# A change to a kernel

A Trainium2 kernel in raw Bass. Each change is traced through the code before it is run; then its result is given, and at the end why.

## The inputs

The reference program's inputs, by name, type and shape:

~~~text
x: float32 [8, 112, 256]
ctx_512: float32 [8, 375, 128]
L0_attn_Wih_q: float32 [1024, 256]
L0_attn_Whh_q: float32 [1024, 256]
L0_attn_b_q: float32 [1024]
L0_attn_Wih_k: float32 [1024, 256]
L0_attn_Whh_k: float32 [1024, 256]
L0_attn_b_k: float32 [1024]
L0_attn_Wq1: float32 [64, 256]
L0_attn_bq1: float32 [64]
L0_attn_Wq2: float32 [1024, 64]
L0_attn_bq2: float32 [1024]
L0_attn_Wk1: float32 [64, 256]
L0_attn_bk1: float32 [64]
L0_attn_Wk2: float32 [256, 64]
L0_attn_bk2: float32 [256]
L0_attn_Wv: float32 [256, 256]
L0_attn_bv: float32 [256]
L0_attn_Wo: float32 [256, 1024]
L0_xattn_Wq: float32 [256, 256]
L0_xattn_bq: float32 [256]
L0_xattn_Wk: float32 [128, 256]
L0_xattn_bk: float32 [256]
L0_xattn_Wv: float32 [128, 256]
L0_xattn_bv: float32 [256]
L0_ffn_w_gate: int32 [768, 256]
L0_ffn_w_up: int32 [768, 256]
L0_ffn_w_down: int32 [256, 768]
L1_attn_Wq: float32 [256, 256]
L1_attn_bq: float32 [256]
L1_attn_Wk: float32 [256, 256]
L1_attn_bk: float32 [256]
L1_attn_Wv: float32 [256, 256]
L1_attn_bv: float32 [256]
L1_attn_Wo: float32 [256, 256]
L1_attn_bo: float32 [256]
L1_xattn_Wq: float32 [256, 256]
L1_xattn_bq: float32 [256]
L1_xattn_Wk: float32 [128, 256]
L1_xattn_bk: float32 [256]
L1_xattn_Wv: float32 [128, 256]
L1_xattn_bv: float32 [256]
L1_xattn_Wo: float32 [256, 256]
L1_xattn_bo: float32 [256]
L1_ffn_gate_w: float32 [9, 256]
L1_ffn_dyn_gate_w: float32 [8, 128, 256]
L1_ffn_dyn_up_w: float32 [8, 128, 256]
L1_ffn_dyn_down_w: float32 [8, 256, 128]
L1_ffn_sh_gate_w: float32 [1, 512, 256]
L1_ffn_sh_up_w: float32 [1, 512, 256]
L1_ffn_sh_down_w: float32 [1, 256, 512]
L2_attn_Wq: float32 [256, 1024]
L2_attn_Wk: float32 [256, 512]
L2_attn_Wv: float32 [256, 512]
L2_attn_Wo: float32 [1024, 256]
L2_xattn_ln1_g: float32 [256]
L2_xattn_ln1_b: float32 [256]
L2_xattn_ln2_g: float32 [256]
L2_xattn_ln2_b: float32 [256]
L2_xattn_a1_wq: float32 [16, 256, 32]
L2_xattn_a1_wk: float32 [16, 256, 32]
L2_xattn_a1_wv: float32 [16, 256, 32]
L2_xattn_a1_li1_w: float32 [512, 256]
L2_xattn_a1_li1_b: float32 [256]
L2_xattn_a1_lnx_g: float32 [256]
L2_xattn_a1_lnx_b: float32 [256]
L2_xattn_a1_lny_g: float32 [256]
L2_xattn_a1_lny_b: float32 [256]
L2_xattn_a1_ln3_g: float32 [256]
L2_xattn_a1_ln3_b: float32 [256]
L2_xattn_a1_li2_w: float32 [256, 1024]
L2_xattn_a1_li2_b: float32 [1024]
L2_xattn_a1_li3_w: float32 [1024, 256]
L2_xattn_a1_li3_b: float32 [256]
L2_xattn_a2_wq: float32 [16, 256, 32]
L2_xattn_a2_wk: float32 [16, 128, 32]
L2_xattn_a2_wv: float32 [16, 128, 32]
L2_xattn_a2_li1_w: float32 [512, 256]
L2_xattn_a2_li1_b: float32 [256]
L2_xattn_a2_lnx_g: float32 [256]
L2_xattn_a2_lnx_b: float32 [256]
L2_xattn_a2_lny_g: float32 [128]
L2_xattn_a2_lny_b: float32 [128]
L2_xattn_a2_ln3_g: float32 [256]
L2_xattn_a2_ln3_b: float32 [256]
L2_xattn_a2_li2_w: float32 [256, 1024]
L2_xattn_a2_li2_b: float32 [1024]
L2_xattn_a2_li3_w: float32 [1024, 256]
L2_xattn_a2_li3_b: float32 [256]
L2_ffn_w1_w: float32 [1024, 256]
L2_ffn_w1_s: float32 [1024]
L2_ffn_w2_w: float32 [1024, 256]
L2_ffn_w2_s: float32 [1024]
L2_ffn_h1_w: float32 [1024, 1024]
L2_ffn_h1_s: float32 [1024]
L2_ffn_h2_w: float32 [1024, 1024]
L2_ffn_h2_s: float32 [1024]
L2_ffn_w3_w: float32 [256, 1024]
L2_ffn_w3_s: float32 [256]
L3_attn_Wp: float32 [256, 40]
L3_attn_bp: float32 [40]
L3_attn_Wv: float32 [256, 256]
L3_attn_Wo: float32 [256, 256]
L3_xattn_Wq: float32 [256, 256]
L3_xattn_Wkv: float32 [512, 128]
L3_xattn_Wo: float32 [256, 256]
L3_ffn_gate_w: float32 [1024, 256]
L3_ffn_up_w: float32 [1024, 256]
L3_ffn_down_w: float32 [256, 1024]
L3_ffn_s_in: float32 [1]
L3_ffn_s_in_down: float32 [1]
~~~

## The kernel

This version passes the check below. Parts that the changes do not touch are left out, as marked.

~~~python
import numpy as np
import concourse.bass as bass
import concourse.mybir as mybir
from concourse.alu_op_type import AluOpType as ALU
F32 = mybir.dt.float32
BF16 = mybir.dt.bfloat16
I32 = mybir.dt.int32
ACT = mybir.ActivationFunctionType
AX = mybir.AxisListType.X
P = 128
B, S, D = 8, 112, 256
T = B * S
KD = D // P
CK, CD = 375, 128
CC = 3
CR = CK // CC
HALF = B // 2
HT = HALF * S
# ... lines 19 to 22 left out
    def __init__(self, nc, stack, name, step=1):
        self.sem = stack.enter_context(nc.semaphore(name))
        self.step, self.sent, self.base = step, 0, 0
    def up(self):
        self.sent += self.step
        return self.sem, self.step
    def __call__(self, n):
        return self.sem, self.base + n * self.step
    def now(self):
        return self.sem, self.sent
    def count(self):
        return (self.sent - self.base) // self.step
class Signals:
    def __init__(self, nc, stack):
        self.every = []
        def new(name):
            self.every.append(Signal(nc, stack, name))
            return self.every[-1]
        self.stage_done = new("stage_done")
        self.vstep = new("vstep")
# ... lines 43 to 50 left out
        self.q_ready = new("q_ready")
        self.qm_ready = new("qm_ready")
        self.k_full = new("k_full")
        self.k_ready = new("k_ready")
        self.v_full = new("v_full")
        self.v_ready = new("v_ready")
        self.sc_full = new("sc_full")
        self.masked = new("masked")
        self.nmax_ready = new("nmax_ready")
        self.exp_done = new("exp_done")
        self.pt_full = new("pt_full")
        self.pt_v = new("pt_v")
# ... lines 63 to 85 left out
        self.gates_sum = new("gates_sum")
        self.gates_in = new("gates_in")
        self.act_sig = new("act_sig")
        self.act_tanh = new("act_tanh")
        self.cell_ready = new("cell_ready")
        self.tc_ready = new("tc_ready")
        self.h_parts = new("h_parts")
        self.h_kept = new("h_kept")
# ... lines 94 to 110 left out
        self.agree_read = new("agree_read")
        self.wq_ready = new("wq_ready")
# ... lines 113 to 118 stand in the diff
    def rebase(self):
        for signal in self.every:
            signal.base = signal.sent
class Region:
    def __init__(self, mem, start, words):
        self.mem, self.start, self.at, self.end = mem, start, start, start + words
    def take(self, *dims, dt=F32, parts=P):
        n = int(np.prod(dims))
        words = n if dt in (F32, I32) else (n + 1) // 2
        a = self.mem[0:parts, self.at:self.at + words]
        self.at += words
        assert self.at <= self.end, (self.at, self.end)
        if dt is not F32:
            a = a.bitcast(dt)
        names = "abcde"[:len(dims)]
        if len(dims) > 1:
            a = a.rearrange(f"p ({' '.join(names)}) -> p {' '.join(names)}",
                            **{c: d for c, d in zip(names, dims)})
        return a
    def rest(self):
        return Region(self.mem, self.at, self.end - self.at)
def buffers(*regions):
    regions = [r.rest() for r in regions]
    def take(*dims, dt=F32, parts=P):
        n = int(np.prod(dims))
        n = n if dt is not BF16 else (n + 1) // 2
        for r in regions:
            if r.at + n <= r.end:
                return r.take(*dims, dt=dt, parts=parts)
        raise AssertionError(("no room for", dims))
    return take
class Core:
    def __init__(self, nc, stack, ins, layouts, out):
        self.nc, self.stack, self.ins, self.layouts, self.out = nc, stack, ins, layouts, out
# ... lines 153 to 155 left out
        mem = stack.enter_context(nc.sbuf_tensor("memory", [P, words], F32))
        ps = stack.enter_context(nc.psum_tensor("banks", [P, 8, 512], F32))
        self.mem, self.banks = mem, ps
        self.bank = lambda n, parts=P, cols=512: ps[0:parts, n, 0:cols]
# ... lines 160 to 166 left out
        self.A = Region(mem, whole.at, 22528)
        whole.at += 22528
        self.Bm = Region(mem, whole.at, 15360)
# ... lines 170 to 172 left out
        self.stats = self.small.take(16, parts=S)
        self.minus_half = self.small.take(1)
        self.stats4 = self.small.take(HALF, 12, parts=S)
        self.ctx = Signal(nc, stack, "ctx_landed", 16)
        self.s.every.append(self.ctx)
        self.bank_free = {}
        self.at = {}
        self.ring, self.ring_at = (), 0
    def load(self, pack, region):
# ... lines 182 to 185 left out
        for name, shape in self.layouts[pack]:
            arrays[name] = region.take(*shape, dt=dt)
        dst = self.mem[:, first:region.at]
        self.nc.sync.dma_start(dst if dt is F32 else dst.bitcast(dt), self.ins[pack]).then_inc(*landed.up())
        return arrays
    def fill(self, n, read):
        if n in self.bank_free:
            self.nc.tensor.wait_ge(*self.bank_free[n])
        self.bank_free[n] = read
    def next_bank(self, key, read):
        n = self.ring[self.ring_at % len(self.ring)]
        self.ring_at += 1
        self.fill(n, read)
        self.at[key] = n
        return n
    def project(self, out, weights, acts):
        n = len(weights)
        for i in range(n):
            ins = self.nc.tensor.matmul(out, weights[i], acts[i], start=i == 0, stop=i == n - 1)
        return ins
# ... lines 206 to 222 left out
class Slots:
    def __init__(self, pieces, gaps):
        self.pieces, self.gaps, self.i = pieces, gaps, 0
    def next(self):
        n, i, gaps = len(self.pieces), self.i, self.gaps
        self.i += 1
        assert self.i <= gaps, (self.i, gaps)
        return self.pieces[-(-n * i // gaps):-(-n * (i + 1) // gaps)]
def start(k):
    nc, s = k.nc, k.s
    SP, PE, A, V, G = nc.sync, nc.tensor, nc.scalar, nc.vector, nc.gpsimd
# ... lines 234 to 245 left out
    nc, s, V, st = k.nc, k.s, k.nc.vector, k.stats4
# ... lines 247 to 265 left out
    s, G, st = k.s, k.nc.gpsimd, k.stats4
# ... lines 267 to 270 left out
    s, PE = k.s, k.nc.tensor
# ... lines 272 to 280 left out
class Attention:
    H, nk, hd = 16, S, 16
# ... lines 283 to 285 left out
    share = 1.0
    near = False
    prologue, epilogue = (), ()
    out_tiles = KD
    key_step, v_bias, bo = 1, True, False
# ... lines 291 to 294 left out
        self.G = self.H // self.Q
# ... lines 296 to 305 left out
        self.P_both = [take(self.Q, self.nk, parts=S) for _ in range(2)]
# ... lines 307 to 312 left out
        for kind, i in self.prologue:
# ... lines 314 to 333 left out
        for kind, i in self.epilogue:
# ... lines 335 to 350 left out
    def wait_prologue(self, b):
        s, PE = self.s, self.nc.tensor
        PE.wait_ge(*s.qm_ready(b + 1))
        PE.wait_ge(*s.k_ready(self.k_pieces * (b + 1)))
# ... lines 355 to 373 left out
        k, s, PE = self.k, self.s, self.nc.tensor
        H, Q, G, C, nk, hd = self.H, self.Q, self.G, self.C, self.nk, self.hd
        k.ring, k.ring_at = self.ring, 0
        self.pe_begin()
        for step, b, i in self.order():
# ... lines 379 to 477 left out
    def wait_keys(self, b):
        self.nc.tensor.wait_ge(*self.s.xT_ready(b + 1))
    def key_source(self):
        return [self.xT[:, j, :] for j in range(KD)]
    def act(self):
        k, s, A = self.k, self.s, self.nc.scalar
        H, Q, G, C, nk = self.H, self.Q, self.G, self.C, self.nk
        self.act_begin()
        for step, b, i in self.order():
# ... lines 487 to 529 left out
    def dve(self):
        k, s, nc, V = self.k, self.s, self.nc, self.nc.vector
        H, Q, G, C, nk, hd = self.H, self.Q, self.G, self.C, self.nk, self.hd
        self.dve_begin()
        for step, b, i in self.order():
# ... lines 535 to 538 left out
                V.tensor_reduce(u["nmax"][:, n:n + 1], k.bank((b * H + n) % 3, S, nk), AX, ALU.max,
                                negate=True).then_inc(*s.nmax_ready.up())
# ... lines 541 to 561 left out
                V.tensor_reduce(u["nmax"][:, n:n + Q], src, AX, ALU.max, negate=True).then_inc(*s.nmax_ready.up())
# ... lines 563 to 638 left out
            elif step == "v":
                (at, rows), F = self.chunks[i], self.w_v.shape[2]
                V.wait_ge(*s.v_full(C * b + i + 1))
                bk = k.bank(k.at["v", b, i], rows, F)
# ... lines 643 to 648 left out
        s, V = self.s, self.nc.vector
# ... lines 650 to 658 left out
    def dve_value(self, u, i, rows, bk):
        s, V = self.s, self.nc.vector
        if self.v_bias is None:
            V.tensor_copy(u["v"][0:rows, i, :], bk).then_inc(*s.v_ready.up())
        else:
            V.tensor_tensor(u["v"][0:rows, i, :], bk, self.v_bias[0:rows, :], ALU.add).then_inc(*s.v_ready.up())
    def dve_finish(self, b, u, y):
        s, V, x = self.s, self.nc.vector, self.k.x[:, b, :]
# ... lines 667 to 673 left out
        s, V, st = self.s, self.nc.vector, self.k.stats
# ... lines 675 to 681 left out
        s, V, st = self.s, self.nc.vector, self.k.stats
        V.wait_ge(*s.rstd_ready(s.stat_ready.count()))
        return V.tensor_scalar(dst, src, st[:, 6:7], st[:, 9:10], ALU.subtract, ALU.mult)
    def dve_turned(self, pt):
        self.nc.vector.tensor_copy(self.xT, pt).then_inc(*self.s.xT_ready.up())
    def pool(self):
        k, s, G = self.k, self.s, self.nc.gpsimd
        self.pool_begin()
        norms = 0
        for step, b, i in self.order():
# ... lines 692 to 697 left out
            elif step == "qm":
                G.wait_ge(*s.q_ready(b + 1))
# ... lines 700 to 707 left out
    def pool_more(self, step, b, i, u):
        pass
class Tiled(Attention):
# ... lines 711 to 717 left out
        self.par = self.hd == 16
    def head(self, g, r):
        return 8 * (g // 2) + 2 * r + g % 2 if self.par else 4 * g + r
    def take_tiled(self, take, bufs):
        self.take_common(take, bufs)
        self.R, self.inv = take(self.tiles, S), take(self.H * self.hd, parts=S)
    def order(self):
        groups = [(b, g) for b in range(B) for g in range(4)]
# ... lines 726 to 755 stand in the diff
    def slot(self, u, g, r):
        rows = slice(32 * r, 32 * r + 32)
# ... lines 758 to 785 stand in the diff
        elif step == "values4":
            g, gi = i, 4 * b + i
            PT_sb = self.PT_both[gi % 2]
            t, m = divmod(g, 2) if self.par else (g, 0)
            if g == 0:
                PE.wait_ge(*s.v_ready(CC * (b + 1)))
                k.fill(6, s.oT_ready(b + 1))
            PE.wait_ge(*s.pt_v(2 * (gi + 1)))
            PE.wait_ge(*s.pt_a(gi + 1))
            for c in range(CC):
                for r in range(4):
# ... lines 797 to 800 left out
                    ins = PE.matmul(k.banks[32 * r:32 * r + 32, 6, t * S:(t + 1) * S], v,
                                    PT_sb[0:CR, c, r * S:(r + 1) * S], start=c == 0 and m == 0,
                                    stop=c == CC - 1 and (m == 1 or not self.par))
            ins.then_inc(*s.val_full.up())
        elif step == "inverse":
            PE.wait_ge(*s.inv_ready(b + 1))
            bank = k.next_bank(("inverse", b), s.r_ready(b + 1))
# ... lines 808 to 828 stand in the diff
                A.wait_ge(*s.val_full(gi - 1))
            A.copy(self.PT_both[gi % 2][0:CR, c, :], k.bank(4 + (CC * gi + c) % 2, CR, 4 * S)).then_inc(*s.pt_a.up())
        elif step == "inverse":
            A.wait_ge(*s.r_full(b + 1))
            if b:
                A.wait_ge(*s.oT_ready(b))
            A.copy(self.R.rearrange("p t s -> p (t s)"),
                   k.bank(k.at["inverse", b], P, self.tiles * S)).then_inc(*s.r_ready.up())
        else:
            super().act_more(step, b, i, u)
# ... lines 839 to 866 stand in the diff
    def __init__(self, k):
        self.k, self.nc, self.s = k, k.nc, k.s
        GT = self.GT
        self.w = k.load("l0a", k.A)
        k.after_pack = k.A.at
# ... lines 872 to 890 stand in the diff
        self.act()
        self.pool()
        self.k.close_stage()
    def pe(self):
        k, s, PE, GT, w, whh = self.k, self.s, self.nc.tensor, self.GT, self.w, self.whh
        for half in range(2):
            norm_half_pe(k, self.xn, half)
        PE.wait_ge(*k.landed["l0a"].now())
        for half in range(2):
            PE.wait_ge(*s.xT_ready(2 * half + 2))
            for n in range(2 * GT):
                l, g = divmod(n, GT)
                at = 2 * GT * half + n
                k.fill(at % 4, s.gates_sum(at + 1))
                k.project(k.bank(at % 4, P, HT), [w["wih"][:, l, j, g * P:(g + 1) * P] for j in range(KD)],
                          [k.xnT[:, j, half * HALF:(half + 1) * HALF, :] for j in range(KD)]).then_inc(*s.up_full.up())
        PE.wait_ge(*s.gates_sum(4 * GT))
        PE.wait_ge(*s.whh_a(4))
# ... lines 909 to 941 stand in the diff
            norm_half_pool(k, half)
        G.wait_ge(*k.landed["l0a_whh"].now())
        for l in range(2):
            G.wait_ge(*s.whh_a(2 * l + 1))
            G.tensor_tensor(self.raw[:, l], self.raw[:, l], self.whh[:, 0, l], ALU.subtract).then_inc(*s.whh_g.up())
            G.wait_ge(*s.whh_a(2 * l + 2))
            G.wait_ge(*s.whh_g(2 * l + 1))
# ... lines 949 to 956 stand in the diff
            norm_half_dve(k, half, k.x, self.xn, k.xnT[:, :, half * HALF:(half + 1) * HALF, :], half)
        V.wait_ge(*k.landed["l0a_bias"].now())
        for half in range(2):
            for n in range(2 * GT):
# ... lines 961 to 1009 stand in the diff
    out_tiles = 8
    k_pieces = 1
    prologue = (("hid", 0), ("hid", 1), ("queries", 0), ("queries", 1), ("keys", 0), ("v", 0))
    epilogue = (("oT", 0), ("oT", 1), ("y", 0))
# ... lines 1014 to 1017 left out
        self.w, self.bias, self.hs = lstm.w, lstm.bias, lstm.hs
        take = buffers(Region(k.mem, k.Bm.start, 5000), Region(k.mem, k.after_pack, k.A.start + 22528 - k.after_pack))
# ... lines 1020 to 1022 left out
        self.take_common(take, [dict(qm=take(8, 2, S), kT=take(4, S), v=take(1, D, parts=S)) for _ in range(2)])
        self.w_v, self.v_bias, self.w_out = self.w["wv"], self.bias["bv"], self.w["wo"]
# ... lines 1025 to 1028 left out
    def wait_prologue(self, b):
        s, PE = self.s, self.nc.tensor
        PE.wait_ge(*s.q_ready(2 * b + 2))
        PE.wait_ge(*s.k_ready(b + 1))
    def wait_keys(self, b):
        self.batch = b
    def key_source(self):
        return [self.k.xnT[:, j, self.batch, :] for j in range(KD)]
    def pe_more(self, step, b, i, u):
        k, s, PE, w = self.k, self.s, self.nc.tensor, self.w
        if step == "hid":
            bank = k.next_bank(("hid", b, i), s.hid_ready(2 * b + i + 1))
            k.project(k.bank(bank, 64, S), [w[("wq1", "wk1")[i]][:, j, :] for j in range(KD)],
                      [self.hs[:, i, j, b, :] for j in range(KD)]).then_inc(*s.hid_full.up())
# ... lines 1043 to 1058 left out
        k, s, V = self.k, self.s, self.nc.vector
# ... lines 1060 to 1066 left out
        k, s, V = self.k, self.s, self.nc.vector
# ... lines 1068 to 1084 left out
class CrossL0(Attention):
    H, nk, hd = 1, CK, D
    scale, qm, k_pieces = 1.0, None, KD
    prologue = (("stats", 0), ("xn", 0), ("xT", 0), ("k", 0), ("k", 1), ("v", 0), ("v", 1), ("v", 2), ("q", 0))
    epilogue = (("add", 0),)
# ... lines 1090 to 1092 left out
        take = buffers(k.work, k.extra, k.extra_b)
        self.xn, self.xT, self.ctx = take(D, parts=S), take(KD, S), take(CK)
        self.o = take(D, parts=S)
        self.take_common(take, [dict(q=take(KD, S), kT=take(KD, CK), v=take(CC, D)) for _ in range(2)])
        self.w_q, self.q_bias, self.w_k, self.k_bias = w["wq"], w["bq"], w["wk"], w["bk"]
        self.w_v, self.v_bias = w["wv"], w["bv"]
    def sp(self):
        k, s, SP = self.k, self.s, self.nc.sync
        for b in range(B):
            if b:
                SP.wait_ge(*s.v_ready(CC * b))
            SP.dma_start(self.ctx, k.ins["ctxT"][b]).then_inc(*k.ctx.up())
# ... lines 1105 to 1112 left out
    def wait_keys(self, b):
        self.nc.tensor.wait_ge(*self.k.ctx(b + 1))
    def key_source(self):
        return [self.ctx]
    def wait_prologue(self, b):
        s, PE = self.s, self.nc.tensor
        PE.wait_ge(*s.q_ready(b + 1))
        PE.wait_ge(*s.k_ready(KD * (b + 1)))
# ... lines 1121 to 1125 left out
        s, V, x = self.s, self.nc.vector, self.k.x[:, b, :]
        if step == "add":
            V.wait_ge(*s.o_ready(b + 1))
            V.tensor_tensor(x, x, self.o, ALU.add).then_inc(*s.x_ready.up())
# ... lines 1130 to 1143 stand in the diff
        self.k_bias, self.v_bias, self.bo = w.get("bk"), w.get("bv"), w.get("bo")
        self.parity = take(2)
        self.q_bias = take(2, KD) if "bq" in w else None
    def sp(self):
# ... lines 1148 to 1155 stand in the diff
        self.nc.scalar.wait_ge(*self.k.landed[self.pack].now())
    def dve_begin(self):
        k, s, V = self.k, self.s, self.nc.vector
        V.wait_ge(*k.landed[self.pack].now())
        V.tensor_reduce(self.parity, k.rows16.rearrange("p (r m) -> p m r", m=2), AX, ALU.add).then_inc(*s.vstep.up())
        V.wait_ge(*s.vstep.now())
        V.tensor_scalar(self.parity, self.parity, self.scale, None, ALU.mult).then_inc(*s.vstep.up())
# ... lines 1163 to 1165 left out
        if self.q_bias is not None:
            for m in range(2):
                ins = V.tensor_scalar(self.q_bias[:, m, :], self.w["bq"], self.parity[:, m:m + 1], None, ALU.mult)
# ... lines 1169 to 1177 stand in the diff
            if self.q_bias is None:
                ins = V.tensor_scalar(u["q"][:, m], ps, self.parity[:, m:m + 1], None, ALU.mult)
            else:
                ins = V.scalar_tensor_tensor(out=u["q"][:, m], in0=ps, scalar=self.parity[:, m:m + 1],
                                             in1=self.q_bias[:, m, :].unsqueeze(2).broadcast_to([P, KD, S]),
                                             op0=ALU.mult, op1=ALU.add)
        ins.then_inc(*s.q_ready.up())
    def dve_value(self, u, i, rows, bk):
        s, V = self.s, self.nc.vector
        of = lambda a, m: a.rearrange("p (n m d) -> p n m d", m=2, d=16)[:, :, m, :]
        for m in range(2):
            if self.v_bias is None:
                ins = V.tensor_copy(of(u["v"][0:rows, i, m, :], m), of(bk, m))
            else:
                ins = V.tensor_tensor(of(u["v"][0:rows, i, m, :], m), of(bk, m), of(self.v_bias[0:rows, :], m), ALU.add)
        ins.then_inc(*s.v_ready.up())
class L1Attn(Attention):
    H, nk, hd = 16, S, 16
    scale, k_pieces, key_step, spread, share, near = 0.25, 1, 2, True, 0.6, True
    prologue = (("stats", 0), ("xn", 0), ("xT", 0), ("k", 0), ("q", 0), ("qm", 0), ("v", 0), ("near", 0))
    epilogue = (("oT", 0), ("y", 0))
    def __init__(self, k):
        super().__init__(k)
        w = self.w = k.packs["l1a"]
        take = buffers(k.work, k.extra, k.extra_b)
        self.xn, self.xT, self.q = take(D, parts=S), take(KD, S), take(KD, S)
        self.o, self.oT = take(D, parts=S), take(KD, S)
        self.q_bias, self.y_sb = take(KD), take(D, parts=S)
        self.take_common(take, [dict(qm=take(self.H, S), kT=take(KD, S), v=take(1, D, parts=S), near=take(D, parts=S))
                                for _ in range(2)])
        self.qm = k.rows16
        self.w_q, self.w_k, self.w_v, self.w_out = w["wq"], w["wk"], w["wv"], w["wo"]
        self.k_bias, self.v_bias, self.bo = w["bk"], w["bv"], w["bo"]
# ... lines 1211 to 1214 left out
    def dve_begin(self):
        s, V = self.s, self.nc.vector
        V.wait_ge(*self.k.landed["l1a"].now())
        V.tensor_scalar(self.q_bias, self.w["bq"], self.scale, None, ALU.mult).then_inc(*s.vstep.up())
# ... lines 1219 to 1221 left out
    def pe_more(self, step, b, i, u):
        k, s, PE = self.k, self.s, self.nc.tensor
        if step == "near":
            PE.wait_ge(*s.v_ready(b + 1))
# ... lines 1226 to 1229 left out
        k, s, V = self.k, self.s, self.nc.vector
# ... lines 1231 to 1233 left out
class L2Attn(Attention):
    H, nk, hd = 8, S, P
# ... lines 1236 to 1238 left out
    prologue = (("stats", 0), ("xn", 0), ("xT", 0), ("rot", 0), ("rot", 1), ("rot", 2), ("v", 0))
    epilogue = (("oT", 0), ("oT", 1), ("y", 0))
# ... lines 1241 to 1245 left out
        take = buffers(k.work, k.extra)
        self.xn, self.xT = take(D, parts=S), take(KD, S)
        self.o, self.oT = take(self.H * P, parts=S), take(self.H, S)
        self.tmp = take(2, 4, S)
        self.take_common(take, [dict(q=take(self.H, S), kT=take(self.KV, S), v=take(1, self.KV * P, parts=S))
                                for _ in range(2)])
        self.w_v, self.w_out = w["wv"], w["wo"]
# ... lines 1253 to 1257 left out
    def wait_prologue(self, b):
        self.nc.tensor.wait_ge(*self.s.rot_ready(3 * (b + 1)))
# ... lines 1260 to 1266 left out
        k, s, PE = self.k, self.s, self.nc.tensor
# ... lines 1268 to 1277 left out
    def dve_more(self, step, b, i, u):
        k, s, V, rope, tmp = self.k, self.s, self.nc.vector, self.rope, self.tmp
        if step == "rot":
            dst, slot = self.turned(u, i)
# ... lines 1282 to 1292 left out
    def pool_more(self, step, b, i, u):
        s, G = self.s, self.nc.gpsimd
        if step == "rot":
            dst, slot = self.turned(u, i)
            G.wait_ge(*s.q_ready(3 * b + i + 1))
            G.tensor_tensor(dst, dst, self.tmp[:, slot], ALU.add).then_inc(*s.rot_ready.up())
class L2Block(Attention):
    H, hd = 16, 32
    scale, spread = float(np.float32(32) ** np.float32(-0.5)), True
# ... lines 1302 to 1320 left out
        k, s, PE = self.k, self.s, self.nc.tensor
# ... lines 1322 to 1344 left out
    def dve_more(self, step, b, i, u):
# ... lines 1346 to 1348 left out
        elif step == "xm":
            xm = self.base(b)
# ... lines 1351 to 1366 left out
class L2Block1(L2Block):
    nk = S
    k_pieces, key_step = 1, 4
    lib, ln, ln3 = 4, 0, 8
    prologue = (("ln", 0), ("xm", 0), ("stats", 0), ("xn", 0), ("xT", 0), ("q", 0), ("qm", 0), ("k", 0), ("v", 0))
    epilogue = (("oT", 0), ("y", 0), ("stats3", 0), ("xn3", 0), ("xT3", 0))
# ... lines 1373 to 1388 left out
    def key_source(self):
        return [self.yT[:, j, :] for j in range(KD)]
    def dve_turned(self, pt):
        self.dve_scaled(self.xT, pt, 0, 2)
        self.dve_scaled(self.yT, pt, 4, 6).then_inc(*self.s.xT_ready.up())
class L2Block2(L2Block, Tiled):
    nk, spread, qm = CK, False, None
# ... lines 1396 to 1402 stand in the diff
        take = buffers(Region(k.mem, k.after_acc, k.work.end - k.after_acc), k.a_hi, Region(k.mem, k.Bm.start, 8192))
        self.xn, self.xT, self.xo, self.xl = take(D, parts=S), take(KD, S), take(D, parts=S), take(D, parts=S)
        self.oT, self.ctx = take(4, S), take(CC, P)
        self.cn, self.cT, self.xms = take(CC, P), take(CK), [take(D, parts=S) for _ in range(3)]
# ... lines 1407 to 1415 left out
    def sp(self):
        k, s, SP = self.k, self.s, self.nc.sync
        for b in range(B):
            if b:
                SP.wait_ge(*s.cn_ready(b))
            SP.dma_start(self.ctx[0:CR].rearrange("p c n -> p (c n)"), k.ins["ctxN"][b]).then_inc(*k.ctx.up())
    def dve_turned(self, pt):
        self.dve_scaled(self.xT, pt, 12, 14).then_inc(*self.s.xT_ready.up())
    def wait_keys(self, b):
        self.nc.tensor.wait_ge(*self.s.cT_ready(b + 1))
    def key_source(self):
        return [self.cT]
# ... lines 1428 to 1437 left out
    def dve_more(self, step, b, i, u):
        k, s, V, cst, ctx = self.k, self.s, self.nc.vector, self.cst, self.ctx
        if step == "cstat":
            V.wait_ge(*k.ctx(b + 1))
# ... lines 1442 to 1450 left out
            V.tensor_scalar(cst[0:CR, :, 8], cst[0:CR, :, 7], EPS, None, ALU.add).then_inc(*s.ctx_stat.up())
# ... lines 1452 to 1461 left out
        else:
            super().dve_more(step, b, i, u)
    def pool_more(self, step, b, i, u):
        s, G, cst = self.s, self.nc.gpsimd, self.cst
        if step == "cstat":
# ... lines 1467 to 1472 stand in the diff
    prologue = (("stats", 0), ("xn", 0), ("xT", 0), ("paths", 0), ("right", 0), ("v", 0))
    epilogue = (("oT", 0), ("y", 0))
    bo = v_bias = None
    R = 8 * DEPTH
    AGREE_BANKS = (0, 1, 6)
# ... lines 1478 to 1505 left out
    def pe_more(self, step, b, i, u):
        k, s, PE = self.k, self.s, self.nc.tensor
        if step == "paths":
            PE.wait_ge(*s.xT_ready(b + 1))
            bank = k.next_bank(("paths", b), s.path_ready(b + 1))
            k.project(k.bank(bank, self.R, S), [self.w["wp"][:, j, :] for j in range(KD)],
                      self.key_source()).then_inc(*s.path_full.up())
# ... lines 1513 to 1525 left out
    def act_more(self, step, b, i, u):
        k, s, A = self.k, self.s, self.nc.scalar
        if step == "paths":
            A.wait_ge(*s.path_full(b + 1))
            A.activation(u["left"][0:self.R, :], k.bank(k.at["paths", b], self.R, S), ACT.Tanh,
                         bias=self.bp[0:self.R, :], scale=0.5).then_inc(*s.path_ready.up())
    def dve_more(self, step, b, i, u):
# ... lines 1533 to 1536 left out
        elif step == "agree":
# ... lines 1538 to 1540 left out
            part = k.bank(self.AGREE_BANKS[d % 3], S, 4 * S).rearrange("p (h s) -> p h s", h=4)
# ... lines 1542 to 1558 left out
    def pool_more(self, step, b, i, u):
        s, G = self.s, self.nc.gpsimd
        if step == "right":
            G.wait_ge(*s.path_ready(b + 1))
            self.rights(G, u, 1).then_inc(*s.right_g.up())
class Gated:
    HALF_BANKS = (0, 2, 4)
# ... lines 1566 to 1671 left out
    def copy(self, out, a):
        self.V.wait_ge(*self.s.vstep.now())
        self.V.tensor_copy(out, a).then_inc(*self.s.vstep.up())
# ... lines 1675 to 1684 left out
class L1Ffn:
    E, TOP, CAP = 8, 4, 140
    def __init__(self, k):
# ... lines 1688 to 1690 left out
        E = self.E
# ... lines 1692 to 2201 left out
def run_stage(k, name):
# ... lines 2203 to 2225 left out
    elif name == "l2_xattn":
        L2Block1(k).run()
        w, f = k.packs["l2x"], k.packs["l2x_rows"]
        row = lambda n: f["rows"][0:S, n, :]
# ... lines 2230 to 2254 left out
def lay_out(i):
# ... lines 2256 to 2260 left out
    def row(b):
# ... lines 2262 to 2270 left out
    packs["consts"] = {
# ... lines 2272 to 2278 left out
        "ones": np.ones((P, S), np.float32),
# ... lines 2280 to 2286 stand in the diff
    packs["l0a"] = {
# ... lines 2288 to 2357 left out
    ctx = f("ctx_512")
# ... lines 2359 to 2376 left out
~~~

## The check

Each version is built for the chip and then run in the instruction-level simulator with its race detector on. The run must end, and the outputs must be finite and agree with the reference within bounds. A version can fail by a data race, a semaphore race, a deadlock, NaN or inf, wrong values, a read of memory that it has not written, or a refusal by the build. The simulator fills memory that was never written with NaN and refuses most reads of bytes that still belong to an earlier tile. The race detector takes semaphore waits and drains, with what follows from them, as order. Queue order serves between TensorE's matmuls and transposes, except in the row-tile case below; on another engine it does not order a compute instruction's write after an earlier compute instruction's read, whatever the distance. It also counts as data races, when nothing orders them, two engines on one PSUM bank and 32-partition quadrant, reads included; two matmuls from different row tiles of one tiling mode into one bank and quadrant; and two Pool instructions in which different Q7 cores both read or both write the same 16 partitions, the cores being counted from each operand's start partition. A wait on an engine's compute instruction covers its earlier compute instructions. Most reads of SBUF or PSUM bytes last written under another tensor's name are refused, padding included.

## Change 1, to the kernel above

~~~diff
--- before.py
+++ after.py
@@ -113,6 +113,11 @@
         self.tp16_full = new("tp16_full")
         self.tp16_done = new("tp16_done")
         self.quant_ready = new("quant_ready")
+        self.h_hi = new("h_hi")
+        self.h_mid = new("h_mid")
+        self.xw_in = new("xw_in")
+        self.whh_scaled = new("whh_scaled")
+        self.share_ready = new("share_ready")
         self.inv_ready = new("inv_ready")
         self.r_full = new("r_full")
         self.r_ready = new("r_ready")
@@ -726,30 +731,32 @@
         for kind, i in self.prologue:
             yield kind, 0, i
         yield "four", 0, 0
+        yield "low", 0, 0
+        yield "high", 0, 0
         for at, (b, g) in enumerate(groups):
-            if g == 0:
-                pieces = [(kind, b + 1, i) for kind, i in self.prologue if b + 1 < B]
-                last = [(kind, b - 1, i) for kind, i in self.epilogue if b > 0]
-                third = len(pieces) // 3
-                early, late = Slots(pieces[:third], 4), Slots(last + pieces[third:], 8)
-            gap = (early.next, late.next, late.next, tuple)[g]
+            pieces = [[(kind, b + ahead, i) for kind, i, ahead in gap if 0 <= b + ahead < B] for gap in self.plan[g]]
             after = groups[at + 1] if at + 1 < len(groups) else None
             if after:
                 yield "four", *after
             yield "turn4", b, (g, 0)
-            yield from gap()
+            if after:
+                yield "low", *after
+            if b and g == 1:
+                yield "norm", b - 1, 0
+            yield from pieces[0]
             yield "turn4", b, (g, 1)
-            yield from gap()
+            yield from pieces[1]
+            if after:
+                yield "high", *after
             yield "turn4", b, (g, 2)
-            yield from gap()
+            yield from pieces[2]
             if at:
                 yield "values4", *groups[at - 1]
-            if b and g == 0:
-                yield "norm", b - 1, 0
             if g == 3:
-                yield "inverse", b, 0
-            yield from gap()
+                yield "share", b, 0
+            yield from pieces[3]
         yield "values4", B - 1, 3
+        yield "inverse", B - 1, 0
         yield "norm", B - 1, 0
         for kind, i in self.epilogue:
             yield kind, B - 1, i
@@ -758,28 +765,28 @@
         if self.par:
             return u["q"][rows, g % 2, g // 2, :], u["kT"][rows, g // 2, :]
         return u["q"][rows, g, :], u["kT"][rows, g, :]
-    def wait_prologue(self, b):
-        s, PE = self.s, self.nc.tensor
-        PE.wait_ge(*s.q_ready(b + 1))
-        PE.wait_ge(*s.k_ready(self.k_pieces * (b + 1)))
     def pe_more(self, step, b, i, u):
         k, s, PE = self.k, self.s, self.nc.tensor
         if step == "four":
             if i == 0:
-                self.wait_prologue(b)
+                PE.wait_ge(*s.q_ready(b + 1))
+            if i == 0 or not self.par or i == 2:
+                PE.wait_ge(*s.k_ready(self.k_pieces * b + (i // 2 if self.par else i) + 1))
             for bank in range(4):
                 k.fill(bank, s.exp_done(16 * b + 4 * i + bank + 1))
+            for bank in range(4):
                 q, kT = self.slot(u, i, bank)
                 ins = PE.matmul(k.bank(bank, S, CK), q, kT, start=True, stop=True)
-            ins.then_inc(*s.sc_full.up())
+                if bank % 2:
+                    ins.then_inc(*s.sc_full.up())
         elif step == "turn4":
             (g, c), gi = i, 4 * b + i[0]
             P_sb, bank = self.P_both[gi % 2], 4 + (CC * gi + c) % 2
             PE.wait_ge(*s.exp_done(16 * b + 4 * g + 4))
-            if c == 1:
+            if c == 0:
                 k.fill(bank, s.pt_a(gi + 1))
             else:
-                k.fill(bank, s.pt_v(2 * gi + c // 2 + 1))
+                k.fill(bank, s.pt_v(2 * gi + c))
             for r in range(4):
                 ins = k.tp(k.bank(bank, CR, 4 * S)[:, r * S:(r + 1) * S], P_sb[:, r, c * CR:(c + 1) * CR])
             ins.then_inc(*s.pt_full.up())
@@ -808,21 +815,34 @@
             for t in range(self.tiles):
                 ins = k.tp(k.bank(bank, P, self.tiles * S)[:, t * S:(t + 1) * S], self.inv[:, t * P:(t + 1) * P])
             ins.then_inc(*s.r_full.up())
+        elif step == "vv":
+            self.wait_keys(b)
+            src, w, F = self.key_source(), self.w_v, self.w_v.shape[2]
+            bank = k.next_bank(("v", b, 0), s.v_ready(CC * b + 2))
+            for c in range(2):
+                k.project(k.bank(bank, CR, 2 * F)[:, c * F:(c + 1) * F], [a[:, c * CR:(c + 1) * CR] for a in src],
+                          [w[:, j, :] for j in range(len(src))]).then_inc(*s.v_full.up())
         else:
             super().pe_more(step, b, i, u)
+    def act_weigh(self, u, b, i, r):
+        gi, n = 4 * b + i, self.head(i, r)
+        self.nc.scalar.activation(self.P_both[gi % 2][:, r, :], self.k.bank(r, S, CK), ACT.Exp,
+                                  bias=u["nmax"][:, 4 * i + r:4 * i + r + 1], scale=1.0,
+                                  accum_out=u["total"][:, n:n + 1]).then_inc(*self.s.exp_done.up())
     def act_more(self, step, b, i, u):
         k, s, A = self.k, self.s, self.nc.scalar
-        if step == "four":
+        if step == "low":
             gi = 4 * b + i
-            A.wait_ge(*s.nmax_ready(gi + 1))
+            A.wait_ge(*s.nmax_ready(2 * gi + 1))
             if gi >= 2:
                 A.wait_ge(*s.pt_full(CC * (gi - 1)))
-            for r in range(4):
-                n = self.head(i, r)
-                A.activation(self.P_both[gi % 2][:, r, :], k.bank(r, S, CK), ACT.Exp,
-                             bias=u["nmax"][:, 4 * i + r:4 * i + r + 1], scale=1.0,
-                             accum_out=u["total"][:, n:n + 1]).then_inc(*s.exp_done.up())
-        elif step == "turn4" and i[1] == 1:
+            self.act_weigh(u, b, i, 0)
+            self.act_weigh(u, b, i, 1)
+        elif step == "high":
+            A.wait_ge(*s.nmax_ready(2 * (4 * b + i) + 2))
+            self.act_weigh(u, b, i, 2)
+            self.act_weigh(u, b, i, 3)
+        elif step == "turn4" and i[1] == 0:
             (g, c), gi = i, 4 * b + i[0]
             A.wait_ge(*s.pt_full(CC * gi + c + 1))
             if gi >= 2:
@@ -839,28 +859,43 @@
     def dve_more(self, step, b, i, u):
         k, s, V = self.k, self.s, self.nc.vector
         if step == "four":
-            V.wait_ge(*s.sc_full(4 * b + i + 1))
-            V.tensor_reduce(u["nmax"][:, 4 * i:4 * i + 4], k.banks[0:S, 0:4, 0:CK], AX, ALU.max,
-                            negate=True).then_inc(*s.nmax_ready.up())
+            for h in range(2):
+                V.wait_ge(*s.sc_full(2 * (4 * b + i) + h + 1))
+                V.tensor_reduce(u["nmax"][:, 4 * i + 2 * h:4 * i + 2 * h + 2], k.banks[0:S, 2 * h:2 * h + 2, 0:CK], AX,
+                                ALU.max, negate=True).then_inc(*s.nmax_ready.up())
         elif step == "turn4":
             (g, c), gi = i, 4 * b + i[0]
-            if c != 1:
+            if c:
                 V.wait_ge(*s.pt_full(CC * gi + c + 1))
                 if gi >= 2:
                     V.wait_ge(*s.val_full(gi - 1))
                 V.tensor_copy(self.PT_both[gi % 2][0:CR, c, :],
                               k.bank(4 + (CC * gi + c) % 2, CR, 4 * S)).then_inc(*s.pt_v.up())
-        elif step == "inverse":
+        elif step == "share":
             V.wait_ge(*s.exp_done(16 * (b + 1)))
-            V.reciprocal(self.inv.rearrange("p (n d) -> p n d", n=16),
-                         u["total"][:, 0:16].unsqueeze(2).broadcast_to([S, 16, self.hd])).then_inc(*s.inv_ready.up())
+            V.reciprocal(u["inv"], u["total"]).then_inc(*s.share_ready.up())
         elif step == "norm":
             V.wait_ge(*s.val_full(4 * (b + 1)))
             V.wait_ge(*s.r_ready(b + 1))
             V.tensor_tensor(self.oT, k.bank(6, P, self.tiles * S).rearrange("p (t s) -> p t s", t=self.tiles), self.R,
                             ALU.mult).then_inc(*s.oT_ready.up())
+        elif step == "vv":
+            F = self.w_v.shape[2]
+            for c in range(2):
+                V.wait_ge(*s.v_full(CC * b + c + 1))
+                self.dve_value(u, c, CR, k.bank(k.at["v", b, 0], CR, 2 * F)[:, c * F:(c + 1) * F])
         else:
             super().dve_more(step, b, i, u)
+    def pool_more(self, step, b, i, u):
+        s, G = self.s, self.nc.gpsimd
+        if step == "share":
+            G.wait_ge(*s.share_ready(b + 1))
+            if b:
+                G.wait_ge(*s.r_full(b))
+            G.tensor_copy(self.inv.rearrange("p (n d) -> p n d", n=16),
+                          u["inv"].unsqueeze(2).broadcast_to([S, 16, self.hd])).then_inc(*s.inv_ready.up())
+        else:
+            super().pool_more(step, b, i, u)
 DEPTH = 5
 class Recurrence:
     GT = 8
@@ -872,19 +907,19 @@
         self.whh = k.A.take(3, 2, KD, GT * P, dt=BF16)
         self.raw = k.load("l0a_whh", k.A)["whh"]
         self.bias = k.load("l0a_bias", k.biases)
-        self.xW = Region(k.mem, k.Bm.start, 15360).take(2, S, GT, B)
+        self.xW = Region(k.mem, k.Bm.start, 15360).take(2, S, GT * B)
         wk = k.work.rest()
         self.hs = wk.take(2, KD, B, S)
         self.xn = wk.take(HALF, D, parts=S)
-        self.gates = wk.take(2, GT, B)
-        self.cell = wk.take(2, KD, B)
-        self.prod = wk.take(2, 2, KD, B)
-        self.tc = wk.take(2, KD, B)
-        self.h = wk.take(2, KD, B)
-        self.left = wk.take(2, KD, B)
-        self.hp = wk.take(2, 2, 3, KD, B, dt=BF16)
-        self.bank = [k.bank(l, P, 3 * GT * B).rearrange("p (s g b) -> p s g b", s=3, g=GT) for l in range(2)]
-        self.free = wk
+        self.sums = wk.take(2, GT * B)
+        self.gates = wk.take(2, 5, KD * B)
+        self.prod = wk.take(2, 2, KD * B)
+        self.tc = wk.take(2, KD * B)
+        self.h = wk.take(2, 3, KD * B)
+        self.upper = [self.h[:, l].rearrange("p s c -> p (s c)").bitcast(BF16).rearrange(
+            "p (s c two) -> p s c two", s=3, two=2)[:, :, :, 1] for l in range(2)]
+        flat = k.banks.rearrange("p n c -> p (n c)")
+        self.slots = [flat[:, 1024 * l + 320:1024 * l + 576].rearrange("p (s c) -> p s c", s=4) for l in range(2)]
     def run(self):
         self.dve()
         self.pe()
@@ -909,33 +944,46 @@
         PE.wait_ge(*s.whh_g(4))
         for t in range(S):
             for l in range(2):
-                PE.wait_ge(*s.h_parts(max(2 * t + l, 1)))
-                for g in range(GT):
-                    for j in range(KD):
-                        for part in range(3):
+                for part in (2, 1, 0):
+                    if part == 2:
+                        PE.wait_ge(*s.h_hi(max(2 * t + l, 1)))
+                    elif part == 1 and t:
+                        PE.wait_ge(*s.h_mid(2 * t + l - 1))
+                    elif part == 0 and t:
+                        PE.wait_ge(*s.h_parts(2 * t + l - 1))
+                    for g in range(GT):
+                        for j in range(KD):
                             ins = self.nc.tensor.matmul(
-                                self.bank[l][:, part:3, g, :], whh[:, part, l, j, g * P:(g + 1) * P],
-                                self.hp[:, t % 2, l, 0:3 - part, j, :], start=g == 0 and j == 0 and part == 0,
-                                stop=j == KD - 1 and part == 2, skip_group_check=True)
+                                self.slots[l][:, part:3, g * B:(g + 1) * B], whh[:, part, l, j, g * P:(g + 1) * P],
+                                self.upper[l][:, 0:3 - part, j * B:(j + 1) * B], start=part == 2 and g == 0 and j == 0,
+                                stop=j == KD - 1 and part == 0, skip_group_check=True)
                 ins.then_inc(*s.gates_full.up())
     def act(self):
         k, s, A = self.k, self.s, self.nc.scalar
         A.wait_ge(*k.landed["l0a_whh"].now())
         for l in range(2):
+            A.activation(self.raw[:, l, :, 0:6 * P], self.raw[:, l, :, 0:6 * P], ACT.Copy, scale=0.25)
+            A.activation(self.raw[:, l, :, 6 * P:8 * P], self.raw[:, l, :, 6 * P:8 * P], ACT.Copy,
+                         scale=0.5).then_inc(*s.whh_scaled.up())
+        for l in range(2):
+            A.wait_ge(*s.whh_scaled(l + 1))
             A.copy(self.whh[:, 0, l], self.raw[:, l]).then_inc(*s.whh_a.up())
             A.wait_ge(*s.whh_g(2 * l + 1))
             A.copy(self.whh[:, 1, l], self.raw[:, l]).then_inc(*s.whh_a.up())
+        A.wait_ge(*s.gates_sum(4 * self.GT))
+        for l in range(2):
+            self.act_input(0, l)
         for t in range(S):
             for l in range(2):
-                g = self.gates[:, l]
                 A.wait_ge(*s.gates_in(2 * t + l + 1))
-                A.activation(g[:, 0:6, :], g[:, 0:6, :], ACT.Sigmoid).then_inc(*s.act_sig.up())
-                A.activation(g[:, 6:8, :], g[:, 6:8, :], ACT.Tanh).then_inc(*s.act_tanh.up())
-                if l:
-                    A.wait_ge(*s.cell_ready(2 * t + 1))
-                    A.activation(self.tc[:, 0], self.cell[:, 0], ACT.Tanh).then_inc(*s.tc_ready.up())
-                    A.wait_ge(*s.cell_ready(2 * t + 2))
-                    A.activation(self.tc[:, 1], self.cell[:, 1], ACT.Tanh).then_inc(*s.tc_ready.up())
+                A.activation(self.gates[:, l, 1:5, :].rearrange("p g c -> p (g c)"), self.sums[:, l],
+                             ACT.Tanh).then_inc(*s.act_tanh.up())
+                if t + 1 < S:
+                    self.act_input(t + 1, l)
+                A.wait_ge(*s.cell_ready(2 * t + l + 1))
+                A.activation(self.tc[:, l], self.gates[:, l, 0], ACT.Tanh, scale=0.5).then_inc(*s.tc_ready.up())
+    def act_input(self, t, l):
+        self.nc.scalar.copy(self.slots[l][:, 3, :], self.xW[:, l, t, :]).then_inc(*self.s.xw_in.up())
     def pool(self):
         k, s, G = self.k, self.s, self.nc.gpsimd
         for half in range(2):
@@ -949,8 +997,9 @@
             G.tensor_tensor(self.whh[:, 2, l], self.raw[:, l], self.whh[:, 1, l], ALU.subtract).then_inc(*s.whh_g.up())
         for t in range(S):
             for l in range(2):
-                G.wait_ge(*s.h_parts(2 * t + l + 2))
-                G.tensor_copy(self.hs[:, l, :, :, t], self.h[:, l]).then_inc(*s.h_kept.up())
+                G.wait_ge(*s.h_hi(2 * t + l + 2))
+                G.tensor_scalar(self.hs[:, l, :, :, t], self.h[:, l, 0].rearrange("p (k b) -> p k b", k=KD), 0.5, None,
+                                ALU.mult).then_inc(*s.h_kept.up())
     def dve(self):
         k, s, V, GT = self.k, self.s, self.nc.vector, self.GT
         for half in range(2):
@@ -961,49 +1010,50 @@
                 l, g = divmod(n, GT)
                 at = 2 * GT * half + n
                 V.wait_ge(*s.up_full(at + 1))
-                V.tensor_scalar(self.xW[:, l, :, g, half * HALF:(half + 1) * HALF].rearrange("p t b -> p b t"),
-                                k.bank(at % 4, P, HT).rearrange("p (b t) -> p b t", b=HALF),
-                                self.bias["b_lstm"][:, n:n + 1], None, ALU.add).then_inc(*s.gates_sum.up())
-        V.memset(self.cell, 0.0)
-        V.memset(self.hp, 0.0).then_inc(*s.h_parts.up())
-        V.wait_ge(*s.h_parts(1))
-        V.wait_ge(*s.gates_sum(4 * GT))
-        before = 4 * GT
+                dst = self.xW[:, l].rearrange("p t (g b) -> p g b t", g=GT)[:, g, half * HALF:(half + 1) * HALF, :]
+                V.tensor_scalar(dst, k.bank(at % 4, P, HT).rearrange("p (b t) -> p b t", b=HALF),
+                                self.bias["b_lstm"][:, n:n + 1], 0.5 if g < 6 else 1.0, ALU.add,
+                                ALU.mult).then_inc(*s.gates_sum.up())
+        V.memset(self.gates, 0.0)
+        V.memset(self.h, 0.0).then_inc(*s.h_hi.up())
+        V.wait_ge(*s.h_hi(1))
         for t in range(S):
-            self.dve_gates(t, 0, before)
+            self.dve_gates(t, 0)
+            if t:
+                self.dve_left(t - 1, 1)
             self.dve_cells(t, 0)
-            self.dve_gates(t, 1, before)
+            self.dve_gates(t, 1)
             self.dve_state(t, 0)
+            self.dve_left(t, 0)
             self.dve_cells(t, 1)
             self.dve_state(t, 1)
-    def dve_gates(self, t, l, before):
+    def dve_gates(self, t, l):
         s, V = self.s, self.nc.vector
+        V.wait_ge(*s.xw_in(2 * t + l + 1))
         V.wait_ge(*s.gates_full(2 * t + l + 1))
-        V.tensor_reduce(self.gates[:, l].rearrange("p g b -> p (g b)"),
-                        self.bank[l].rearrange("p s g b -> p (g b) s"), AX, ALU.add).then_inc(*s.gates_sum.up())
-        V.wait_ge(*s.gates_sum(before + 2 * t + l + 1))
-        V.tensor_tensor(self.gates[:, l], self.gates[:, l], self.xW[:, l, t], ALU.add).then_inc(*s.gates_in.up())
+        V.tensor_reduce(self.sums[:, l], self.slots[l].rearrange("p s c -> p c s"), AX,
+                        ALU.add).then_inc(*s.gates_in.up())
     def dve_cells(self, t, l):
-        s, V, gates, prod = self.s, self.nc.vector, self.gates, self.prod
-        V.wait_ge(*s.act_sig(2 * t + l + 1))
-        V.tensor_tensor(prod[:, l, 0], gates[:, l, 2:4, :], self.cell[:, l], ALU.mult)
+        s, V, gates, prod = self.s, self.nc.vector, self.gates[:, l], self.prod[:, l]
         V.wait_ge(*s.act_tanh(2 * t + l + 1))
-        V.tensor_tensor(prod[:, l, 1], gates[:, l, 0:2, :], gates[:, l, 6:8, :], ALU.mult).then_inc(*s.vstep.up())
+        V.scalar_tensor_tensor(out=prod, in0=gates[:, 1:3, :], scalar=1.0, in1=gates[:, 0:5:4, :], op0=ALU.add,
+                               op1=ALU.mult).then_inc(*s.vstep.up())
         V.wait_ge(*s.vstep.now())
-        V.tensor_tensor(self.cell[:, l], prod[:, l, 0], prod[:, l, 1], ALU.add).then_inc(*s.cell_ready.up())
+        V.scalar_tensor_tensor(out=gates[:, 0], in0=prod[:, 0], scalar=0.5, in1=prod[:, 1], op0=ALU.mult,
+                               op1=ALU.add).then_inc(*s.cell_ready.up())
     def dve_state(self, t, l):
-        s, V, h, left = self.s, self.nc.vector, self.h, self.left
-        hp, o, tc = self.hp[:, (t + 1) % 2, l], self.gates[:, l, 4:6, :], self.tc[:, l]
+        s, V = self.s, self.nc.vector
         V.wait_ge(*s.tc_ready(2 * t + l + 1))
         if t:
             V.wait_ge(*s.h_kept(2 * t + l - 1))
-        V.tensor_tensor(hp[:, 0], o, tc, ALU.mult)
-        V.tensor_tensor(h[:, l], o, tc, ALU.mult).then_inc(*s.vstep.up())
-        V.wait_ge(*s.vstep.now())
-        V.tensor_tensor(hp[:, 1], h[:, l], hp[:, 0], ALU.subtract)
-        V.tensor_tensor(left[:, l], h[:, l], hp[:, 0], ALU.subtract).then_inc(*s.vstep.up())
-        V.wait_ge(*s.vstep.now())
-        V.tensor_tensor(hp[:, 2], left[:, l], hp[:, 1], ALU.subtract).then_inc(*s.h_parts.up())
+        V.scalar_tensor_tensor(out=self.h[:, l, 0], in0=self.gates[:, l, 3], scalar=1.0, in1=self.tc[:, l], op0=ALU.add,
+                               op1=ALU.mult).then_inc(*s.h_hi.up())
+    def dve_left(self, t, l):
+        s, V, h, upper = self.s, self.nc.vector, self.h[:, l], self.upper[l]
+        V.wait_ge(*s.h_hi(2 * t + l + 2))
+        V.tensor_tensor(h[:, 1], h[:, 0], upper[:, 0], ALU.subtract).then_inc(*s.h_mid.up())
+        V.wait_ge(*s.h_mid(2 * t + l + 1))
+        V.tensor_tensor(h[:, 2], h[:, 1], upper[:, 1], ALU.subtract).then_inc(*s.h_parts.up())
 class L0Attn(Attention):
     H, nk, hd = 16, S, 64
     o_banks = (6, 7)
@@ -1130,14 +1180,18 @@
 class Cross(Tiled):
     hd = 16
     scale, k_pieces, qm = 0.25, KD, None
-    prologue = (("stats", 0), ("xn", 0), ("k", 0), ("k", 1), ("xT", 0), ("q", 0), ("v", 0), ("v", 1), ("v", 2))
+    prologue = (("stats", 0), ("xn", 0), ("k", 0), ("xT", 0), ("q", 0), ("k", 1), ("vv", 0))
+    plan = (((("v", 2, 0), ("stats", 0, 1)), (), (("xn", 0, 1), ("inverse", 0, -1)), ()),
+            ((("xT", 0, 1),), (), (("k", 0, 1),), ()),
+            ((("q", 0, 1),), (), (("k", 1, 1),), ()),
+            ((("y", 0, -1),), (), (("vv", 0, 1),), ()))
     epilogue = (("y", 0),)
     def __init__(self, k, pack):
         super().__init__(k)
         self.pack = pack
         w = self.w = k.packs[pack]
         take = buffers(k.work, k.extra, k.extra_b)
-        self.xn, self.xT, self.ctx = take(D, parts=S), take(KD, S), take(CK)
+        self.xn, self.xT, self.ctx = take(D, parts=S), take(KD, S), take(2, CK)
         self.oT, self.y_sb = take(KD, S), take(D, parts=S)
         self.take_tiled(take, [dict(q=take(2, KD, S), kT=take(KD, CK), v=take(CC, 2, D)) for _ in range(2)])
         self.w_q, self.w_k, self.w_v, self.w_out = w["wq"], w["wk"], w["wv"], w["wo"]
@@ -1148,8 +1202,10 @@
         k, s, SP = self.k, self.s, self.nc.sync
         for b in range(B):
             if b:
-                SP.wait_ge(*s.v_ready(CC * b))
-            SP.dma_start(self.ctx, k.ins["ctxT"][b]).then_inc(*k.ctx.up())
+                SP.wait_ge(*k.ctx(b))
+            if b > 1:
+                SP.wait_ge(*s.v_ready(CC * (b - 1)))
+            SP.dma_start(self.ctx[:, b % 2, :], k.ins["ctxT"][b]).then_inc(*k.ctx.up())
     def pe_begin(self):
         self.nc.tensor.wait_ge(*self.k.landed[self.pack].now())
     def act_begin(self):
@@ -1169,9 +1225,10 @@
         ins.then_inc(*s.vstep.up())
         V.wait_ge(*s.vstep.now())
     def wait_keys(self, b):
+        self.batch = b
         self.nc.tensor.wait_ge(*self.k.ctx(b + 1))
     def key_source(self):
-        return [self.ctx]
+        return [self.ctx[:, self.batch % 2, :]]
     def dve_query(self, b, u, ps):
         s, V = self.s, self.nc.vector
         for m in range(2):
@@ -1396,7 +1453,12 @@
     k_pieces = 4
     lib, ln, ln3 = 6, 2, 16
     prologue = (("cstat", 0), ("ln", 0), ("cn", 0), ("xm", 0), ("cT", 0), ("stats", 0), ("k", 0), ("xn", 0), ("k", 1),
-                ("xT", 0), ("k", 2), ("q", 0), ("k", 3), ("v", 0), ("v", 1), ("v", 2))
+                ("xT", 0), ("k", 2), ("q", 0), ("v", 0))
+    plan = (((("inverse", 0, -1), ("cstat", 0, 1)), (("v", 1, 0), ("ln", 0, 1)), (("k", 3, 0), ("xm", 0, 1)),
+             (("stats", 0, 1),)),
+            ((("v", 2, 0), ("xn", 0, 1)), (("xT", 0, 1),), (("cn", 0, 1), ("cT", 0, 1)), ()),
+            ((("q", 0, 1),), (("y", 0, -1),), (("k", 0, 1), ("stats3", 0, -1)), ()),
+            ((("k", 1, 1), ("xn3", 0, -1)), (("xT3", 0, -1),), (("k", 2, 1),), (("v", 0, 1),)))
     epilogue = (("y", 0), ("stats3", 0), ("xn3", 0), ("xT3", 0))
     def __init__(self, k):
         super().__init__(k)
@@ -1467,6 +1529,8 @@
             G.wait_ge(*s.ctx_stat(b + 1))
             G.tensor_tensor(cst[0:CR, :, 9], cst[0:CR, :, 8], self.k.minus_half[0:CR, :].broadcast_to([CR, CC]),
                             ALU.pow).then_inc(*s.ctx_rstd.up())
+        else:
+            super().pool_more(step, b, i, u)
 class L3Attn(Attention):
     H, nk, hd = 8, S, 32
     agree, spread = True, True
@@ -2280,7 +2344,7 @@
         "turn8": row(c32(8 - np.arange(8))),
         "spread": pad(c32((1.0 - 0.6) * near.T)),
     }
-    order = [0, 1, 3, 2]
+    order = [1, 0, 3, 2]
     gates = lambda w: w.reshape(4, D, -1)[order].reshape(4 * D, -1)
     both = lambda n: np.stack([inout(gates(f(f"L0_attn_{n}_q")).T), inout(gates(f(f"L0_attn_{n}_k")).T)], 1)
     wk2 = f("L0_attn_Wk2").reshape(4, 64, 64)
~~~

### Trace

1. Hunks in order.
- Signals: five new semaphores.
- `order`: steps `low`, `high`, `share`; pieces come from `plan`; `norm` moves to g == 1.
- PE `four`, `turn4`: two `sc_full` increments per group, per-piece `k_ready` waits, new readers of banks 4/5.
- PE `vv`: two value chunks in one ring bank; ScalarE exps split in two; ScalarE copies c == 0.
- DVE: two max reductions, `share`, `vv`; Pool writes `self.inv`.
- Recurrence buffers: `slots` in banks 0 to 3, `upper` as a bf16 view of `h`.
- Recurrence PE, ScalarE, Pool, DVE: new waits, tanh-only gates, scaled weights.
- Cross: `plan`, `ctx` doubled, SP waits, `key_source`.
- L2Block2: `plan`, Pool dispatch.
- Host gate order `[1, 0, 3, 2]`.

2. Recurrence banks. `slots[0]` is words 320 to 576: slots 0 to 2 lie in bank 0 (320 to 512), slot 3 in bank 1. `slots[1]` is words 1344 to 1600: banks 2 and 3. PE writes banks 0/2 and ScalarE writes banks 1/3. Can ScalarE's write meet DVE's read? `act_input(t + 1, l)` follows `A.wait_ge(*s.gates_in(2 * t + l + 1))`, and the next read waits on `xw_in(2 * t + l + 1)`. The `xw_in` counts are 1, 2 for t = 0, then 3, 4, up to 224. The first writes follow `gates_sum(32)`. Both directions are ordered.

3. Recurrence counts. The memset is `h_hi` 1 and `dve_state(t, l)` is 2t+l+2, so PE at (1,0) waits for 2 = state(0,0), and at (111,1) for 223 = state(110,1). `dve_left(t, l)` is number 2t+l+1, and PE's 2t+l-1 names left(t-1, l). That step is issued before the `dve_gates` that depends on it, so no cycle forms. The PE wait on `h_hi` also covers DVE's previous read of the slots. The rewrite of `h[:, l, 0]` after `dve_left` read it is covered by the `vstep` wait of an intervening `dve_cells`, and Pool's read by `h_kept(2 * t + l - 1)`. `prod` and the cell are ordered through `cell_ready` and `tc_ready`. `sums` is rewritten after `act_tanh`.

4. Accumulation and values. One `start` per (t, l), on part 2, g 0, j 0, clears the bits of the bank; the first write to each column then overwrites and later ones add. Gate slots 1 to 4 hold f, i, o, g. `gates[:, 0:5:4]` is cell and g. With C = 2c, `0.5 * (tf+1) * C + (ti+1) * g` equals 2(fc + ig). `h[:, l, 0]` is 2h, so the weight scales 0.25 and 0.5 and Pool's 0.5 agree. The bf16 view starts 2 bytes into a word, which is element-aligned. Whether the removed `self.free` is used elsewhere is left out.

5. `four`, `low`, `high`. `sc_full` rises after banks 1 and 3: values 1, 2 for gi 0, and 63, 64 for gi 31, matching `2 * gi + h + 1`. DVE reads banks 0, 1 while PE may write 2, 3; ScalarE reads 0, 1 after `nmax_ready(2 * gi + 1)` while DVE reads 2, 3. The next `four` waits for `exp_done` of all four banks. `high` has no `pt_full` wait, but ScalarE has already passed `pt_full(CC * (gi - 1))` in `low`. The four row tiles go to four different banks.

6. `k_ready`. Cross: i = 0 waits 2b+1, i = 2 waits 2b+2, and i = 1 reuses `kT[rows, 0]`. L2Block2: `k` 3 of batch b is issued in group (b,0), `four` (b,3) in group (b,2) waits 4b+4, and pieces 0 to 2 of b+1 follow. The counts hold.

7. `turn4`. Banks run 4, 5, 4 for gi 0, then 5, 4, 5. Readers are `pt_a(gi + 1)` for c = 0 and `pt_v` 2gi+1, 2gi+2 for c = 1, 2, as DVE's `if c:` produces them. `values4` waits for `pt_v(2 * (gi + 1))` and `pt_a(gi + 1)`, which still name all three copies.

8. `share`, `inverse`, `norm`. `share` b closes group (b,3), `inverse` b comes in (b+1,0), `norm` b in (b+1,1), ahead of `values4` (b+1,0), whose `fill(6, ...)` waits for `oT_ready(b + 1)`. Pool rewrites `self.inv` after `r_full(b)`. DVE rewrites `u["inv"]` two batches later, after `r_ready`, which follows `inv_ready`. The allocation of `u["inv"]` and `u["total"]` is left out.

9. `ctx` in Cross. Each DMA waits for the full count of the one before, so one is in flight. Slot b % 2 is refilled after `v_ready(3 * (b - 1))`, which is chunk 2 of batch b-2, the last PE reader of that slot. For b = 2 the value is 3, produced in group (0,0), before `k` 0 of batch 2 needs it.

10. `vv`. The bank view is `k.bank(bank, CR, 2 * F)`; `v=take(CC, 2, D)` gives F = 256, so 512 words fill one bank on partitions 0 to 124. `src` has one element, so each `project` is one matmul. For b = 0, PE writes columns 0 to 256 and raises `v_full` to 1, then writes columns 256 to 512 of the same bank and raises it to 2. DVE, at c = 0, runs `V.wait_ge(*s.v_full(CC * b + c + 1))`, which is 1, and then reads `[:, 0:256]` twice in `dve_value`. Does anything order these reads against the second matmul? PE has no wait between its two matmuls: `next_bank` waits only for the previous user, and records `v_ready(CC * b + 2)` for the next one. DVE's earlier waits name PE work issued before `vv`. The wait for value 2 comes only after the c = 0 reads. The Trainium skill, PSUM — Partial Sum Buffer, states that two engines on one bank and quadrant collide even at different columns. A VectorE read and a TensorE write on all four quadrants of one bank stand unordered. The same recurs for b = 1 (values 4, 5) up to b = 7 (22, 23).

11. Remaining places. The `v_full` order is `vv` b, `v` 2 of b, `vv` b+1, which matches 3b+1 to 3b+3. L2Block2 uses no `vv`; its `v` 2 and `k` 3 precede `cT` of b+1, and the waits of `cT` are left out. Growth in Cross is 375 words for `ctx`, too small to sum.

12. Weighing. The recurrence and the reordered attention steps close on printed waits, and no printed line gives the build a reason to refuse. The `vv` conflict of step 10 lacks order on every schedule and arises in the prologue of the first Cross stage. The run should stop there with a PSUM bank conflict between DVE's read of chunk 0 and PE's write of chunk 1.

Verdict before the run: it fails with a data race (chance of passing: 5 in 100).

### Result

The version failed with a data race.

~~~text
PsumBankConflict: PSUM bank conflict (core 0): DVE READ(banks) and the earlier PE WRITE(banks) both use PSUM bank 7, partitions 0-31, and nothing orders them: the earlier instruction is PE instruction #12282 and engine DVE is only synchronized with PE instructions through #12281.
Prior Instruction I-20720 :  PE Matmult out=[dt.float32@banks_set+3840:[[4096, 125], [1, 256]]] in=[dt.float32@memory_set+8268:[[53100, 128], [1, 256]], dt.float32@memory_set+45993:[[53100, 128], [1, 125]]] start_tensor_calc=True stop_tensor_calc=True tile_size=(128, 128) tile_position=(0, 0)  update:S[v_full]++1
Current Instruction I-22665 : DVE TensorTensor wait:S[v_full]>=41 out=[dt.float32@memory_set+48296:[[53100, 125], [32, 8], [1, 16]]] in=[dt.float32@banks_set+3584:[[4096, 125], [32, 8], [1, 16]], dt.float32@memory_set+9040:[[53100, 125], [32, 8], [1, 16]]] op=AluOpType.add 
~~~

## Trying a fix

Step 10 found this fault: the DVE read at word 3584 is chunk 0 in bank 7, and PE #12282 writes chunk 1 at word 3840. The wait `S[v_full]>=41` reaches only #12281. The repair tried here makes DVE wait for both matmuls before either read.

~~~diff
--- before.py
+++ after.py
@@ -882,6 +882,6 @@
         elif step == "vv":
             F = self.w_v.shape[2]
+            V.wait_ge(*s.v_full(CC * b + 2))
             for c in range(2):
-                V.wait_ge(*s.v_full(CC * b + c + 1))
                 self.dve_value(u, c, CR, k.bank(k.at["v", b, 0], CR, 2 * F)[:, c * F:(c + 1) * F])
         else:
~~~

The single wait for `CC * b + 2` orders both DVE reads after the second matmul, and `next_bank` already keeps later PE writes behind both reads. PE has no wait between the two matmuls, so no cycle forms, and no count or buffer changes. The remaining risk is a second fault that the first one hid in the Cross or L2Block2 schedules, whose waits and allocations are partly left out. Chance of passing: 82 in 100.

The patched version passed the check.

The run confirms that one wait for `CC * b + 2` ahead of the loop orders the DVE reads after both matmuls, and that no second fault shows in the check; the patched version was not run on a chip. The patch cures the fault. It gives up the overlap of the chunk 0 reads with the second matmul, which the shared bank does not allow, and keeps the packed bank. The "must" in the text of the try is too wide: a bank for each chunk, or a PE wait for the chunk 0 reads before the second matmul, would also keep the chunk 0 reads apart from the second matmul.

## Why change 1 failed

The deciding rule comes from the Trainium skill, PSUM — Partial Sum Buffer: two engines on one bank and quadrant collide even at different columns. Before the change the `v` step called `next_bank` for each chunk, so PE waited for the bank's previous reader before each chunk's matmul, and DVE waited for that chunk's own increment.

A chip would be harmed where the accesses overlap: the same page reports a `PSUM_COLLISION` error and mostly wrong data for the colliding reader (not run).

The trace in hindsight. Step 10 decided it and named the reported pair; its values 1, 2, then 4, 5, up to 22, 23 recount correctly.

Step 8's "`share` b closes group (b,3)" is false for L2Block2: `yield from pieces[3]` follows with `("v", 0, 1)`.

Step 10 inferred F = 256 from `v=take(CC, 2, D)`; the message's `[1, 256]` confirms it. Its claim about DVE's earlier waits, step 8's reuse of `u["inv"]` and step 12's "first Cross stage" rested on left-out lines; 41 likely means b = 0 above a base of 40.

The patched version's simulator pass, with only the `vv` wait changed, settles the doubts about `self.free`, `u["inv"]` and the `cT` waits for the check.

To carry over. When a change packs two matmul outputs into one PSUM bank and a shared 32-partition quadrant, check that each VectorE or ScalarE access to either part is ordered, before or after, with every matmul into that bank and quadrant, for example by waiting for the increment of the last matmul before the first read; disjoint columns do not separate the engines.
